# A change to a kernel

A Trainium2 kernel in raw Bass. Each change is traced through the code before it is run; then its result is given, and at the end why.

## The inputs

From the reference program:

~~~python
kernel_name = 'mk_xattn_ffn_d1_seqx_r8_d59c8d'
~~~

The reference program's inputs, by name, type and shape:

~~~text
x: float32 [64, 64, 256]
ctx_1024: float32 [64, 64, 128]
fside_BxSx2_0: float32 [64, 64, 2]
L0_xattn_Wq: float32 [256, 256]
L0_xattn_Wkv: float32 [128, 512]
L0_xattn_Wout: float32 [256, 256]
L0_xattn_bout: float32 [256]
L0_ffn_Wg: float32 [8, 256]
L0_ffn_W1: float32 [8, 176, 256]
L0_ffn_W2: float32 [8, 176, 256]
L0_ffn_W3: float32 [8, 256, 176]
~~~

## The kernel

This version passes the check below. Parts that the changes do not touch are left out, as marked.

~~~python
import math
from contextlib import ExitStack
import numpy as np
import concourse.bass as bass
from concourse import mybir
P = 128
ALU = mybir.AluOpType
ACT = mybir.ActivationFunctionType
F32 = mybir.dt.float32
FR = mybir.dt.float32r
BF16 = mybir.dt.bfloat16
I32 = mybir.dt.int32
U32 = mybir.dt.uint32
AX_X = mybir.AxisListType.X
MAGIC = 1.5 * 2.0 ** 23
EPS = 1e-5
class Turn:
    def __init__(self, i, c, u=2):
        self.i, self.c, self.u = i, c, u
    def plus(self, d):
        return Turn(self.i, self.c + d, self.u)
    def times(self, m, d=0):
        return self.i * (self.u * m) + (self.c * m + d)
# ... lines 24 to 26 left out
    def slot(self, ring):
        return self.c % ring
    def round(self, ring):
        return self.i * (self.u // ring) + self.c // ring
# ... lines 31 to 38 left out
    def within(self, end):
        return not isinstance(self.i, int) or 0 <= self.n < end
def xattn_ffn_kernel(nc, x, ctx_in, pos, Wq, Wkv, Wout, bout, Wg, W1, W2, W3, out):
    B, N, D = x.shape
    CD = ctx_in.shape[2]
    E, H, _ = W1.shape
    TOKENS = B * N
    T = TOKENS // P
    KC = D // P
    HEADS, HD = 32, 8
    RG = 4
    GH = 4
    GW = GH * HD
    TR = 4
    SCALE = float(np.float32(1.0) / np.sqrt(np.float32(HD)))
    HA = 96
    HB = H - HA
    OVER = HA - HB
# ... lines 57 to 62 stand in the diff
    x_rows = x.rearrange("b n d -> (b n) d")
    ctx_rows = ctx_in.rearrange("b n d -> (b n) d")
# ... lines 65 to 68 left out
    with ExitStack() as es:
        def sb(name, shape, dt=F32):
            return es.enter_context(nc.sbuf_tensor(name, shape, dt))
# ... lines 72 to 104 stand in the diff
        seen = sb("seen", [P, E], BF16)
# ... lines 106 to 112 stand in the diff
        mask32 = sb("mask32", [P, 32])
        mask = sb("mask", [P, GH])
        ones_pair = sb("ones_pair", [P, 2, 32])
        bout_sb = sb("bout_sb", [P, D])
# ... lines 117 to 119 left out
        cos_t = sb("cos_t", [P, T, 4])
        sin_t = sb("sin_t", [P, T, 2, 4])
        iota_e = sb("iota_e", [P, E])
        iota_ei = sb("iota_ei", [P, E], I32)
        region = sb("region", [P, E])
        dest_i = sb("dest_i", [P, T, 2], I32)
        dest = sb("dest", [P, T, 2])
# ... lines 127 to 138 stand in the diff
        w3_raw = sb("w3_raw", [P, KC, E, H])
        w3_hi = sb("w3_hi", [HA, E, 2, D], FR)
        cntf = sb("cntf", [1, E])
# ... lines 142 to 160 left out
        wdiff = sb("wdiff", [P, T])
# ... lines 162 to 164 left out
        with ExitStack() as attention:
            def early(name, shape):
                return attention.enter_context(nc.sbuf_tensor(name, shape, F32))
            late = early("late", [P, 6144])
            mid = early("mid", [P, 4096])
            xT = early("xT", [P, TR, 3 * P])
# ... lines 171 to 176 left out
        rope_b, rot = mid[:, 3072:3584], mid[:, 3584:4096]
# ... lines 178 to 186 left out
        w_in = sem("w_in")
# ... lines 188 to 195 left out
        rope_tables = sem("rope_tables")
        wt_done = sem("wt_done")
# ... lines 198 to 218 stand in the diff
        spare_in = sem("spare_in")
        cnt_done, cnt_i_done, tab_step, row_done, pad_in, pad2_in = (
            sem(s) for s in ("cnt_done", "cnt_i_done", "tab_step", "row_done", "pad_in", "pad2_in"))
# ... lines 222 to 228 left out
        wdiff_done, wexp_done, wtop_done = sem("wdiff_done"), sem("wexp_done"), sem("wtop_done")
        wg_done, wg_sb, w3_zero = sem("wg_done"), sem("wg_sb"), sem("w3_zero")
# ... lines 231 to 243 stand in the diff
        y_half = rope_a[:].rearrange("p (a d) -> p a d", a=2)
        def weight_bank(n):
# ... lines 246 to 259 left out
        def is_first(t, ahead):
            return isinstance(t.i, int) and t.c == -ahead
# ... lines 262 to 271 left out
        def wait_past(eng, semaphore, value):
            if not (isinstance(value, int) and value <= 0):
                eng.wait_ge(semaphore, value)
        def pipeline(body):
            def do(stage, t, *args):
                if t.within(T):
                    stage(t, *args)
            for c in range(-6, T + 4):
                body(do, Turn(0, c, TR))
        def blocks(eng, body, after, prepare=None):
            def do(stage, b):
                if b.within(NBLK):
                    stage(b)
# ... lines 285 to 311 left out
        def upto(value):
            return min(value, T) if isinstance(value, int) else value
# ... lines 314 to 316 left out
        def _(sp):
            def load_tile(t):
                wait_past(sp, xb_done, t.n - 1)
                wait_past(sp, xT_done, t.n - 1)
# ... lines 321 to 333 stand in the diff
                if c == 4:
                    sp.dma_start(w12b[:], W1[:, P:H, :].rearrange("e h d -> h e d")).then_inc(wf1_in, 16)
# ... lines 336 to 366 left out
            def load_block(b):
# ... lines 368 to 371 left out
                row = sp.value_load(row_i[0:1, bass.ds(b.n, 1)], min_val=0, max_val=E * RC + (SPARE - 1) * P)
# ... lines 373 to 390 left out
        def _(pool):
# ... lines 392 to 406 left out
            nc.gpsimd.iota(dest_i[:], [[P, T], [TOKENS, 2]], base=0, channel_multiplier=1).then_inc(pool_const, 1)
            nc.gpsimd.iota(iota_ei[:], [[1, E]], base=0, channel_multiplier=0).then_inc(pool_const, 1)
# ... lines 409 to 448 stand in the diff
                for c in range(KC):
                    nc.gpsimd.tensor_tensor(
                        km[:, c], kqT[:, t.par, KC + c].rearrange("p (b k) -> p b k", b=2).unsqueeze(2).broadcast_to(
                            [P, 2, GH, N]),
                        mask[:].unsqueeze(1).unsqueeze(3).broadcast_to([P, 2, GH, N]), ALU.mult).then_inc(km_done, 1)
            def scatter(t):
                pool.wait_ge(slot_done, t.n + 1)
                pool.wait_ge(x2c_done, t.n + 1)
                pool.wait_ge(rank_done, upto(t.n + 2))
                for k in range(2):
                    nc.gpsimd.indirect_dma_start(
                        routed[:, :], bass.IndirectOffsetOnAxis(ap=slots[:, t.slot(TR), k:k + 1], axis=0),
# ... lines 461 to 473 stand in the diff
                wait_past(pool, y_out[b.slot(RB)], b.round(RB) * 16)
# ... lines 475 to 493 left out
        def _(dve):
            V = nc.vector
            def stats_of_x(t):
                dve.wait_ge(in_tile[t.par], t.half * 32 + 32)
                wait_past(dve, mv1_done, t.n)
# ... lines 499 to 521 stand in the diff
                    V.tensor_reduce(negmax[:, t.par, 16 * half:16 * half + 16],
                                    ps_s[:, 1024 * half:1024 * half + 1024].rearrange("p (h k) -> p h k", k=N),
                                    AX_X, ALU.max, negate=True).then_inc(max_done, 1)
            def invert_sums(t):
                dve.wait_ge(pv_done, t.times(2, 2))
                wait_past(dve, norm_done, t.n)
                V.reciprocal(rden[:], ps_nd[:, D:2 * D]).then_inc(rden_done, 1)
            def normalise_attn(t):
                dve.wait_ge(rden_done, t.n + 1)
                wait_past(dve, out_done, t.n)
                V.tensor_tensor(attnT[:], ps_nd[:, 0:D], rden[:], ALU.mult).then_inc(norm_done, 1)
            def row(t):
                return xres[:, bass.ds(t.n, 1), :].rearrange("p a d -> p (a d)")
# ... lines 535 to 557 stand in the diff
                                idx8[:, 0:2].unsqueeze(2).broadcast_to([P, 2, E]), ALU.is_equal).then_inc(route_step, 1)
            def join_choices(t):
                dve.wait_ge(route_step, t.times(4, 3))
                wait_past(dve, rank_done, t.n)
                V.tensor_tensor(chosen[:], onehot[:, 0, :], onehot[:, 1, :], ALU.add).then_inc(top_done, 1)
# ... lines 563 to 569 stand in the diff
                V.tensor_tensor(place2[:], onehot[:], place[:].unsqueeze(1).broadcast_to([P, 2, E]), ALU.mult)\
                    .then_inc(route_step, 1)
            def set_slots(t):
                dve.wait_ge(route_step, t.times(4, 4))
                with nc.allow_low_precision(reason="sums of one row number and zeros"):
                    V.tensor_reduce(slots[:, t.slot(TR), :], place2[:], AX_X, ALU.add).then_inc(slot_done, 1)
            steps = [0]
            def step(ins):
                steps[0] += 1
                ins.then_inc(dve_step, 1)
                dve.wait_ge(dve_step, steps[0])
# ... lines 581 to 589 left out
            dve.wait_ge(pool_const, N_POOL_CONST)
            V.tensor_reduce(mask[:], mask32[:].rearrange("p (a h) -> p h a", h=GH), AX_X, ALU.add)\
                .then_inc(dve_const, 1)
            step(V.tensor_copy(iota_e[:], iota_ei[:]))
            V.tensor_scalar(region[:], iota_e[:], float(RC), None, ALU.mult).then_inc(dve_const, 1)
# ... lines 595 to 600 stand in the diff
                        for i in range(2):
                            ins = V.tensor_copy(
                                into.rearrange("p (c r i x m) -> p c r i x m", c=2, r=RG, i=2, m=4)[:, c, :, i]
                                .rearrange("p r (y z) m -> p r y z m", y=2),
                                raw.rearrange("p (r y c z m i) -> p r y c z m i", r=RG, y=2, c=2, z=2, i=2)[
# ... lines 606 to 612 stand in the diff
                    .then_inc(wqk_ready, 1)
# ... lines 614 to 625 left out
            def split_weights(which):
                for n in which:
                    if n == 0:
                        dve.wait_ge(pv_done, 2 * T)
                    dve.wait_ge(wt_hi, n + 1)
                    hi, lo, ps = weight_copy(n)
# ... lines 632 to 650 stand in the diff
                do(mean_of_x, t.plus(5))
                if is_first(t, 5):
# ... lines 653 to 656 left out
            dve.wait_ge(cnt_done, 1)
            tabs = [0]
            def tab(ins):
# ... lines 660 to 666 stand in the diff
            tab(V.tensor_scalar(nblk2[:], nblk[:], MAGIC, None, ALU.subtract))
            V.tensor_scalar(skip[:], nblk2[:], -float(P), float(RC), ALU.mult, ALU.add)
# ... lines 669 to 673 left out
            tab(V.tensor_reduce(blk_first[:], ended_n[:], AX_X, ALU.add))
            tab(V.scalar_tensor_tensor(blk_row[:], jrow[:], float(P), blk_first[:], ALU.mult, ALU.add))
# ... lines 676 to 682 stand in the diff
                V.tensor_tensor(gated[:, b.par, :], act_h[:, b.par, :], ps_h[b.par][:, H:2 * H], ALU.mult)\
# ... lines 684 to 728 left out
        def _(act):
            S = nc.scalar
            def copy_xT(t):
                act.wait_ge(xT_done, t.n + 1)
                wait_past(act, v_done, t.n - TR + 1)
                S.activation(xT[:, t.slot(TR)], ps_tr[:, 0:3 * P], ACT.Copy).then_inc(xT_sb, 1)
            def copy_v(t):
                act.wait_ge(v_done, t.n + 1)
                wait_past(act, pv_done, t.times(2, -2))
                for c in range(2):
# ... lines 739 to 745 stand in the diff
                act.wait_ge(kqT_done, t.n + 1)
                wait_past(act, st_done, t.times(2, -3))
                S.activation(kqT[:, t.par].rearrange("p x n -> p (x n)"), ps_tr[:], ACT.Copy).then_inc(kqT_sb, 1)
            def mask_queries(t):
                act.wait_ge(kqT_sb, t.n + 1)
                wait_past(act, st_done, t.times(2, -3))
                for h in range(GH):
                    ins = S.activation(qm[:, t.par, :, :, h, :],
                                       kqT[:, t.par, 0:KC].rearrange("p c (b k) -> p c b k", b=2), ACT.Copy,
                                       scale=mask[:, h:h + 1])
                ins.then_inc(qm_done, 1)
            def copy_mT(t):
                act.wait_ge(mT_done, t.n + 1)
                wait_past(act, ms_in, t.times(16 * RG, -16 * RG))
                S.activation(mT[:, t.par, :], ps_tr[0:HEADS, 0:P], ACT.Copy).then_inc(mT_sb, 1)
            def exponential(t, half):
                act.wait_ge(st_done, t.times(2, half + 1))
                wait_past(act, pv_done, t.times(2, half - 1))
# ... lines 764 to 782 stand in the diff
                for n in which:
                    act.wait_ge(wt_done, n + 1)
                    hi, _, ps = weight_copy(n)
                    S.activation(hi, ps, ACT.Copy).then_inc(wt_hi, 1)
            def sines():
                act.wait_ge(rope_tables, 1)
                af = ang[:].rearrange("p a t c h -> p a t (c h)")
                S.activation(sin_t[:, :, 0, :], af[:, 0], ACT.Sin, scale=-1.0).then_inc(rope_tables, 1)
                S.activation(sin_t[:, :, 1, :], af[:, 0], ACT.Sin).then_inc(rope_tables, 1)
# ... lines 792 to 803 stand in the diff
                weights(t, 0)
# ... lines 805 to 808 left out
                weights(t, 1)
# ... lines 810 to 816 stand in the diff
            pad_experts(act, E // 2, pad2_in)
# ... lines 818 to 846 left out
        def _(pe):
            M = nc.tensor
            def transpose_x(t):
                pe.wait_ge(xn_done, t.n + 1)
                pe.wait_ge(in_tile[t.par], t.half * 32 + 32)
                wait_past(pe, xT_sb, t.n)
                wait_past(pe, kqT_sb, t.n - 1)
# ... lines 854 to 874 stand in the diff
            def transpose_kq(t):
                pe.wait_ge(rot_done, t.n + 1)
                pe.wait_ge(xT_sb, upto(t.n + 2))
                wait_past(pe, mT_sb, t.n)
# ... lines 879 to 892 left out
            def transpose_max(t):
# ... lines 894 to 900 stand in the diff
                pe.wait_ge(max_done, upto2(t.times(2, 4)))
# ... lines 902 to 910 left out
                for r in range(RG):
                    row = slice(32 * r, 32 * r + 1)
# ... lines 913 to 917 left out
                        ins.then_inc(st_done, 1)
# ... lines 919 to 927 stand in the diff
                        for j in range(4):
# ... lines 929 to 932 left out
                for q in range(2):
                    for j in range(4):
                        r, y = 2 * c + j // 2, j % 2
                        ins = M.matmul(ps_nd[32 * j:32 * j + 32, D + c * P:D + (c + 1) * P], ones_pair[:, q, :],
                                       probs[:, r, :, 2 * y + q, :], start=(q == 0), stop=(q == 1))
# ... lines 938 to 969 stand in the diff
                for n in which:
                    kind, e, c = weight_bank(n)
                    if n == 0:
                        pe.wait_ge(exp_done, 2 * T)
# ... lines 974 to 986 left out
                    else:
                        M.transpose(ps[:, 0:P], w12a[:, e, c * P:(c + 1) * P], ident[:])
                        ins = M.transpose(ps[:, P:H], w12b[:, e, c * P:(c + 1) * P], ident[0:H - P, 0:H - P])
# ... lines 990 to 1026 stand in the diff
                for c in range(KC):
                    ins = M.transpose(ps_tr[:, c * P:(c + 1) * P], xb[:, b.slot(RB), c * P:(c + 1) * P], ident[:])
# ... lines 1029 to 1094 left out
~~~

## The check

Each version is built for the chip and then run in the instruction-level simulator with its race detector on. The run must end, and the outputs must be finite and agree with the reference within bounds. A version can fail by a data race, a semaphore race, a deadlock, NaN or inf, wrong values, a read of memory that it has not written, or a refusal by the build. The simulator fills memory that was never written with NaN and refuses most reads of bytes that still belong to an earlier tile. The race detector takes semaphore waits and drains, with what follows from them, as order. Queue order serves between TensorE's matmuls and transposes, except in the row-tile case below; on another engine it does not order a compute instruction's write after an earlier compute instruction's read, whatever the distance. It also counts as data races, when nothing orders them, two engines on one PSUM bank and 32-partition quadrant, reads included; two matmuls from different row tiles of one tiling mode into one bank and quadrant; and two Pool instructions in which different Q7 cores both read or both write the same 16 partitions, the cores being counted from each operand's start partition. A wait on an engine's compute instruction covers its earlier compute instructions. Most reads of SBUF or PSUM bytes last written under another tensor's name are refused, padding included.

## Change 1, to the kernel above

~~~diff
--- before.py
+++ after.py
@@ -57,6 +57,7 @@
     RC = TOKENS + P
     NBLK = 2 * TOKENS // P + E - 1
     SPARE = E - 1
+    NPAIR = T + 6
     RW = D + 1
     NOWHERE = 1 << 20
     assert N == 64 and P == 2 * N and T % 8 == 0 and CD == P and D == 2 * P
@@ -72,33 +73,37 @@
         def sem(name):
             return es.enter_context(nc.semaphore(name))
         ps_s = es.enter_context(nc.psum_tensor("logit_banks", [P, RG * 512], F32))
-        banks = [ps_s[:, n * 512:(n + 1) * 512] for n in range(RG)] + [
-            es.enter_context(nc.psum_tensor(f"bank{n}", [P, 512], F32)) for n in range(RG, 8)]
-        ps_qk, ps_vo, ps_nd, ps_tr = banks[4:8]
+        ps_qkv = es.enter_context(nc.psum_tensor("qkv_banks", [P, 1024], F32))
+        ps_nd = es.enter_context(nc.psum_tensor("bank6", [P, 512], F32))
+        ps_tr = es.enter_context(nc.psum_tensor("bank7", [P, 512], F32))
+        banks = [ps_s[:, n * 512:(n + 1) * 512] for n in range(RG)] + [ps_qkv[:, 0:512], ps_qkv[:, 512:1024],
+                                                                       ps_nd, ps_tr]
+        ps_q, ps_a, ps_rank = ps_qkv[:, 0:D], ps_qkv[:, D:D + E], ps_qkv[:, D + E:D + 2 * E]
+        ps_k, ps_v = ps_qkv[:, 512:768], ps_qkv[:, 768:1024]
         xres = sb("xres", [P, T, D])
         exp_i = sb("exp_i", [1, NBLK], I32)
         x_sb = sb("x_sb", [P, 2, D])
         ctx_sb = sb("ctx_sb", [P, 2, CD])
         xn = sb("xn", [P, 2, D])
         stats = sb("stats", [P, 2, 6])
-        mv1 = sb("mv1", [P, 2, 2])
-        rstd1 = sb("rstd1", [P, 2])
-        mv2 = sb("mv2", [P, 2, 2])
-        rstd2 = sb("rstd2", [P, 2])
-        var_eps1 = sb("var_eps1", [P, 1])
-        var_eps2 = sb("var_eps2", [P, 1])
-        minus_half = sb("minus_half", [P, 1])
+        mv = sb("mv", [P, NPAIR, 2, 2])
+        var_eps = sb("var_eps", [P, NPAIR, 2])
+        rstd = sb("rstd", [P, NPAIR, 2])
+        negmean = sb("negmean", [P, NPAIR, 2])
+        bias = sb("bias", [P, NPAIR, 2])
+        std1 = sb("std1", [P, NPAIR])
+        minus_half = sb("minus_half", [P, 2])
         rope_a = sb("rope_a", [P, 512])
         negmax = sb("negmax", [P, 2, HEADS])
         mT = sb("mT", [HEADS, 2, P])
-        negmean1 = sb("negmean1", [P, 2])
-        bias2 = sb("bias2", [P, 2])
         ones_row = sb("ones_row", [P, N])
         rden = sb("rden", [P, D])
         attnT = sb("attnT", [P, D])
         xs = sb("xs", [P, TR, 2, RW])
-        x2T = sb("x2T", [P, D])
-        top8 = sb("top8", [P, 8])
+        gate_x = sb("gate_x", [P, TR + 1, E])
+        gate_s = sb("gate_s", [P, E])
+        gate_b = sb("gate_b", [P, E])
+        top8 = sb("top8", [P, T, 8])
         idx8 = sb("idx8", [P, 8], U32)
         onehot = sb("onehot", [P, 2, E])
         chosen = sb("chosen", [P, E], BF16)
@@ -106,7 +111,6 @@
         place = sb("place", [P, E])
         place2 = sb("place2", [P, 2, E])
         slots = sb("slots", [P, TR, 2], I32)
-        topv = sb("topv", [P, T, 2])
         ident = sb("ident", [P, P])
         tri = sb("tri", [P, P], BF16)
         ones_bf = sb("ones_bf", [P, P], BF16)
@@ -127,12 +131,14 @@
         pad_row = sb("pad_row", [P, RW])
         wq_raw = sb("wq_raw", [P, KC, D])
         wkv_raw = sb("wkv_raw", [P, 2 * D])
-        wq_p = sb("wq_p", [P, KC, D])
+        wq_p = sb("wq_p", [P, KC, D + E])
         wk_p = sb("wk_p", [P, D])
         wv_p = sb("wv_p", [P, 2, P])
-        wout_sb = sb("wout_sb", [P, KC, D])
+        wout_sb = sb("wout_sb", [P, KC, D + E])
         wg_raw = sb("wg_raw", [E, D])
-        wgT = sb("wgT", [P, KC, E])
+        wg_sum = sb("wg_sum", [E, 1])
+        wg_mean = sb("wg_mean", [E, 1])
+        wg_c = sb("wg_c", [E, D])
         w12a = sb("w12a", [P, E, D])
         w12b = sb("w12b", [H - P, E, D])
         w12_hi = sb("w12_hi", [P, E, KC, 2 * H], FR)
@@ -198,21 +204,22 @@
         waits_over = sem("waits_over")
         wt_hi = sem("wt_hi")
         wt_sb = sem("wt_sb")
-        stats1_done, mv1_done, rstd1_done, xn_done, xb_done = (
-            sem(s) for s in ("stats1_done", "mv1_done", "rstd1_done", "xn_done", "xb_done"))
-        eps1_done, eps2_done = sem("eps1_done"), sem("eps2_done")
+        stats1_done, mv1_done, xn_done, xb_done = (sem(s) for s in ("stats1_done", "mv1_done", "xn_done", "xb_done"))
+        eps_done, rstd_done, negmean_done, bias_done, std_done = (
+            sem(s) for s in ("eps_done", "rstd_done", "negmean_done", "bias_done", "std_done"))
         xT_done, xT_sb, qk_done, v_done, v_sb = (sem(s) for s in ("xT_done", "xT_sb", "qk_done", "v_done", "v_sb"))
         rope_done, rot_done = sem("rope_done"), sem("rot_done")
         kqT_done, kqT_sb, km_done, qm_done = (sem(s) for s in ("kqT_done", "kqT_sb", "km_done", "qm_done"))
         s_done, max_done, mT_done, mT_sb, ms_in, st_done, exp_done, pv_done = (
             sem(s) for s in ("s_done", "max_done", "mT_done", "mT_sb", "ms_in", "st_done", "exp_done", "pv_done"))
-        negmean1_done, bias2_done = sem("negmean1_done"), sem("bias2_done")
+        gate_x_done, gate_done = sem("gate_x_done"), sem("gate_done")
+        wg_in, wg_centred, wout_T, wout_T_sb, bout_T, bout_T_sb, gate_w, gate_w_sb = (
+            sem(s) for s in ("wg_in", "wg_centred", "wout_T", "wout_T_sb", "bout_T", "bout_T_sb", "gate_w", "gate_w_sb"))
         rden_done, norm_done, out_done, x1_done = (sem(s) for s in ("rden_done", "norm_done", "out_done", "x1_done"))
-        stats2_done, mv2_done, rstd2_done, x2n_done = (
-            sem(s) for s in ("stats2_done", "mv2_done", "rstd2_done", "x2n_done"))
+        stats2_done, mv2_done = sem("stats2_done"), sem("mv2_done")
         x2c_done = sem("x2c_done")
-        x2T_done, x2T_sb, gate_done, top_done, rank_done, rank_read, slot_done = (
-            sem(s) for s in ("x2T_done", "x2T_sb", "gate_done", "top_done", "rank_done", "rank_read", "slot_done"))
+        top_done, rank_done, rank_read, slot_done = (
+            sem(s) for s in ("top_done", "rank_done", "rank_read", "slot_done"))
         route_step = sem("route_step")
         chosen_done = sem("chosen_done")
         scattered = [sem(f"scattered{n}") for n in range(TR)]
@@ -231,13 +238,14 @@
         y_back = [sem(f"y_back{n}") for n in range(4)]
         half_done, o_done = sem("half_done"), sem("o_done")
         o_stored = [sem(f"o_stored{n}") for n in range(4)]
-        N_POOL_CONST, N_DVE_CONST, N_W = 9, 9, 3
+        N_POOL_CONST, N_DVE_CONST, N_W = 9, 9, 2
         NWT = 2 * E * KC + E
         SLOT_BANKS = (0, 4, 4, 0, 4, 4, 0, 0, 4, 4, 0, 0)
         NWA = sum(SLOT_BANKS)
         NWB = NWT - 10
         wt_banks = [banks[0], banks[1], banks[2], banks[3]]
         ps_h, ps_y, ps_hT = banks[0:2], banks[2:4], banks[4:6]
+        woutT, boutT = late[:, 0:512], late[:, 512:768]
         y_sb = w12a[:, 0:RB, :]
         y_in = mid[:].rearrange("p (v k a d) -> p v k a d", v=4, k=2, a=2)
         o_sb = late[:, 0:2048].rearrange("p (v a d) -> p v a d", v=4, a=2)
@@ -321,13 +329,13 @@
                 sp.dma_start(x_sb[:, t.par, :], x_rows[bass.ds(t.times(P), P), :]).then_inc(in_tile[t.par], 16)
                 sp.dma_start(ctx_sb[:, t.par, :], ctx_rows[bass.ds(t.times(P), P), :]).then_inc(in_tile[t.par], 16)
             load_tile(Turn(0, 0, TR))
+            sp.dma_start(wg_raw[:], Wg).then_inc(wg_in, 16)
             sp.dma_start(wq_raw[:], Wq.rearrange("(c p) n -> p c n", p=P)).then_inc(wqk_in, 16)
             sp.dma_start(wkv_raw[:], Wkv).then_inc(wqk_in, 16)
             sp.dma_start(pos_sb[:], pos_rows).then_inc(pos_in, 16)
             load_tile(Turn(0, 1, TR))
             sp.dma_start(bout_sb[:], bout.rearrange("(a n) -> a n", a=1).broadcast_to([P, D])).then_inc(w_in, 16)
-            sp.dma_start(wout_sb[:], Wout.rearrange("(c p) n -> p c n", p=P)).then_inc(w_in, 16)
-            sp.dma_start(wg_raw[:], Wg).then_inc(w_in, 16)
+            sp.dma_start(wout_sb[:, :, 0:D], Wout.rearrange("(c p) n -> p c n", p=P)).then_inc(w_in, 16)
             def load_ffn(c):
                 if c == 2:
                     sp.dma_start(w12a[:], W1[:, 0:P, :].rearrange("e h d -> h e d")).then_inc(wf1_in, 16)
@@ -409,40 +417,37 @@
             nc.gpsimd.iota(jrow_i[:], [[1, NBLK]], base=0, channel_multiplier=0).then_inc(pool_const, 1)
             nc.gpsimd.memset(pad_row[:, D:RW], float(NOWHERE)).then_inc(pool_const, 1)
             nc.gpsimd.memset(onesrow[:], 1.0).then_inc(pool_const, 1)
-            def rstd_of_x(t):
-                pool.wait_ge(mv1_done, t.n + 1)
-                wait_past(pool, rstd1_done, t.n)
-                nc.gpsimd.tensor_scalar(var_eps1[:], mv1[:, t.par, 1:2], EPS, None, ALU.add).then_inc(eps1_done, 1)
-                pool.wait_ge(eps1_done, t.n + 1)
-                wait_past(pool, xn_done, t.n - 1)
-                nc.gpsimd.tensor_tensor(rstd1[:, t.par:t.par + 1], var_eps1[:], minus_half[:], ALU.pow)\
-                    .then_inc(rstd1_done, 1)
-                nc.gpsimd.tensor_scalar(negmean1[:, t.par:t.par + 1], mv1[:, t.par, 0:1], -1.0, None, ALU.mult)\
-                    .then_inc(negmean1_done, 1)
-            def rstd_of_x1(t):
-                pool.wait_ge(mv2_done, t.n + 1)
-                wait_past(pool, rstd2_done, t.n)
-                nc.gpsimd.tensor_scalar(var_eps2[:], mv2[:, t.par, 1:2], EPS, None, ALU.add).then_inc(eps2_done, 1)
-                pool.wait_ge(eps2_done, t.n + 1)
-                wait_past(pool, x2c_done, t.n - 1)
-                nc.gpsimd.tensor_tensor(rstd2[:, t.par:t.par + 1], var_eps2[:], minus_half[:], ALU.pow)\
-                    .then_inc(rstd2_done, 1)
-                pool.wait_ge(rstd2_done, t.n + 1)
-                nc.gpsimd.tensor_scalar(bias2[:, t.par:t.par + 1], mv2[:, t.par, 0:1], rstd2[:, t.par:t.par + 1],
-                                        -1.0, ALU.mult, ALU.mult).then_inc(bias2_done, 1)
+            def pair(t):
+                j = t.c + 4
+                kinds = slice(0 if t.plus(4).within(T) else 1, 2 if t.plus(-2).within(T) else 1)
+                if kinds.start == 0:
+                    pool.wait_ge(mv1_done, t.n + 5)
+                if kinds.stop == 2:
+                    pool.wait_ge(mv2_done, t.n - 1)
+                nc.gpsimd.tensor_scalar(var_eps[:, j, kinds], mv[:, j, kinds, 1], EPS, None, ALU.add)\
+                    .then_inc(eps_done, 1)
+                nc.gpsimd.tensor_scalar(negmean[:, j, kinds], mv[:, j, kinds, 0], -1.0, None, ALU.mult)\
+                    .then_inc(negmean_done, 1)
+                pool.wait_ge(eps_done, j + 1)
+                nc.gpsimd.tensor_tensor(rstd[:, j, kinds], var_eps[:, j, kinds], minus_half[:, kinds], ALU.pow)\
+                    .then_inc(rstd_done, 1)
+                pool.wait_ge(rstd_done, j + 1)
+                if kinds.start == 0:
+                    nc.gpsimd.tensor_tensor(std1[:, j:j + 1], var_eps[:, j, 0:1], rstd[:, j, 0:1], ALU.mult)\
+                        .then_inc(std_done, 1)
+                if kinds.stop == 2:
+                    pool.wait_ge(negmean_done, j + 1)
+                    nc.gpsimd.tensor_tensor(bias[:, j, 1:2], negmean[:, j, 1:2], rstd[:, j, 1:2], ALU.mult)\
+                        .then_inc(bias_done, 1)
             def normalise_x(t):
-                pool.wait_ge(negmean1_done, t.n + 1)
+                pool.wait_ge(negmean_done, t.n + 1)
                 wait_past(pool, xT_done, t.n - 1)
-                nc.gpsimd.tensor_scalar(xn[:, t.par, :], x_sb[:, t.par, :], negmean1[:, t.par:t.par + 1],
-                                        rstd1[:, t.par:t.par + 1], ALU.add, ALU.mult).then_inc(xn_done, 1)
+                nc.gpsimd.tensor_scalar(xn[:, t.par, :], x_sb[:, t.par, :], negmean[:, t.n, 0:1],
+                                        rstd[:, t.n, 0:1], ALU.add, ALU.mult).then_inc(xn_done, 1)
             def add_bias(t):
                 pool.wait_ge(w_in, 16 * N_W)
                 nc.gpsimd.tensor_tensor(xres[:, bass.ds(t.n, 1), :].rearrange("p a d -> p (a d)"),
                                         x_sb[:, t.par, :], bout_sb[:], ALU.add).then_inc(xb_done, 1)
-            def rotate(t):
-                pool.wait_ge(rope_done, t.n + 1)
-                wait_past(pool, kqT_done, t.n)
-                nc.gpsimd.tensor_tensor(rot[:], rope_a[:], rope_b[:], ALU.add).then_inc(rot_done, 1)
             def mask_keys(t):
                 pool.wait_ge(kqT_sb, t.n + 1)
                 wait_past(pool, s_done, t.n)
@@ -461,13 +466,12 @@
                         xs[:, t.slot(TR), k, :], None).then_inc(scattered[t.slot(TR)], 16)
             pool.wait_ge(dve_const, N_DVE_CONST)
             def body(do, t):
-                do(rstd_of_x1, t.plus(-2))
-                do(rstd_of_x, t.plus(4))
+                if t.plus(4).within(T) or t.plus(-2).within(T):
+                    pair(t)
                 do(normalise_x, t.plus(4))
                 do(add_bias, t.plus(4))
-                do(scatter, t.plus(-4))
+                do(scatter, t.plus(-3))
                 do(mask_keys, t.plus(2))
-                do(rotate, t.plus(3))
             pipeline(body)
             def take_dest(b):
                 pool.wait_ge(blk_in[b.slot(RB)], b.round(RB) * 16 + 16)
@@ -499,23 +503,36 @@
                 V.bn_stats(stats[:, 0, :], x_sb[:, t.par, :]).then_inc(stats1_done, 1)
             def mean_of_x(t):
                 dve.wait_ge(stats1_done, t.n + 1)
-                wait_past(dve, xn_done, t.n - 1)
-                V.bn_aggr(mv1[:, t.par, :], stats[:, 0, :]).then_inc(mv1_done, 1)
+                V.bn_aggr(mv[:, t.n, 0, :], stats[:, 0, :]).then_inc(mv1_done, 1)
             def rope(t):
                 dve.wait_ge(qk_done, t.n + 1)
                 if is_first(t, 0):
                     dve.wait_ge(rope_tables, 4)
+                wait_past(dve, v_sb, t.n - 1)
                 wait_past(dve, rot_done, t.n)
-                cos = cos_t[:, bass.ds(t.n, 1), :].rearrange("p a c -> p (a c)")
-                V.tensor_tensor(rope_a[:].rearrange("p (s c) -> p s c", c=4),
-                                ps_qk[:].rearrange("p (s c) -> p s c", c=4),
-                                cos.unsqueeze(1).broadcast_to([P, P, 4]), ALU.mult)
+                cos = cos_t[:, t.n, :]
+                qk = ps_qkv[:].rearrange("p (x f) -> p x f", x=2)[:, :, 0:D]
+                V.tensor_tensor(rope_a[:].rearrange("p (x s c) -> p x s c", x=2, c=4),
+                                qk.rearrange("p x (s c) -> p x s c", c=4),
+                                cos.unsqueeze(1).unsqueeze(1).broadcast_to([P, 2, D // 4, 4]), ALU.mult)
                 for i in range(2):
-                    sn = sin_t[:, bass.ds(t.n, 1), i, :].rearrange("p a c -> p (a c)")
-                    o = rope_b.rearrange("p (s i h c) -> p s i h c", s=4 * RG, i=2, c=4)[:, :, i]
-                    q = ps_qk[:].rearrange("p (s i h c) -> p s i h c", s=4 * RG, i=2, c=4)[:, :, 1 - i]
-                    ins = V.tensor_tensor(o, q, sn.unsqueeze(1).unsqueeze(1).broadcast_to([P, 4 * RG, GH, 4]), ALU.mult)
+                    sn = sin_t[:, t.n, i, :]
+                    o = rope_b.rearrange("p (x s i h c) -> p x s i h c", x=2, s=2 * RG, i=2, c=4)[:, :, :, i]
+                    q = qk.rearrange("p x (s i h c) -> p x s i h c", s=2 * RG, i=2, c=4)[:, :, :, 1 - i]
+                    for x in range(2):
+                        ins = V.tensor_tensor(
+                            o[:, x], q[:, x],
+                            sn.unsqueeze(1).unsqueeze(1).broadcast_to([P, 2 * RG, GH, 4]), ALU.mult)
                 ins.then_inc(rope_done, 1)
+            def keep_gate(t):
+                dve.wait_ge(std_done, t.n + 1)
+                dve.wait_ge(gate_w_sb, 2)
+                V.scalar_tensor_tensor(gate_x[:, t.slot(TR + 1), :], ps_a, std1[:, t.n:t.n + 1], gate_b[:],
+                                       ALU.mult, ALU.add).then_inc(gate_x_done, 1)
+            def rotate(t):
+                dve.wait_ge(rope_done, t.n + 1)
+                wait_past(dve, kqT_done, t.n)
+                V.tensor_tensor(rot[:], rope_a[:], rope_b[:], ALU.add).then_inc(rot_done, 1)
             def peak(t):
                 dve.wait_ge(s_done, t.n + 1)
                 for half in range(2):
@@ -535,23 +552,25 @@
             def residual(t):
                 dve.wait_ge(out_done, t.n + 1)
                 dve.wait_ge(xb_done, t.n + 1)
-                V.tensor_tensor(row(t), ps_vo[:, 0:D], row(t), ALU.add).then_inc(x1_done, 1)
+                V.tensor_tensor(row(t), ps_nd[:, 0:D], row(t), ALU.add).then_inc(x1_done, 1)
+            def scores(t):
+                dve.wait_ge(gate_x_done, t.n + 1)
+                V.tensor_tensor(gate_s[:], ps_nd[:, D:D + E], gate_x[:, t.slot(TR + 1), :], ALU.add)\
+                    .then_inc(gate_done, 1)
             def stats_of_x1(t):
                 dve.wait_ge(x1_done, t.n + 1)
                 wait_past(dve, mv2_done, t.n)
                 V.bn_stats(stats[:, 1, :], row(t)).then_inc(stats2_done, 1)
             def mean_of_x1(t):
                 dve.wait_ge(stats2_done, t.n + 1)
-                wait_past(dve, bias2_done, t.n - 1)
-                V.bn_aggr(mv2[:, t.par, :], stats[:, 1, :]).then_inc(mv2_done, 1)
+                V.bn_aggr(mv[:, t.n + 6, 1, :], stats[:, 1, :]).then_inc(mv2_done, 1)
             def best_scores(t):
                 dve.wait_ge(gate_done, t.n + 1)
                 wait_past(dve, slot_done, t.n)
-                V.max(top8[:], ps_qk[:, 0:E]).then_inc(route_step, 1)
+                V.max(top8[:, t.n, :], gate_s[:]).then_inc(route_step, 1)
             def best_experts(t):
                 dve.wait_ge(route_step, t.times(4, 1))
-                V.max_index(idx8[:], top8[:], ps_qk[:, 0:E]).then_inc(route_step, 1)
-                V.tensor_copy(topv[:, bass.ds(t.n, 1), :].rearrange("p a k -> p (a k)"), top8[:, 0:2])
+                V.max_index(idx8[:], top8[:, t.n, :], gate_s[:]).then_inc(route_step, 1)
             def mark_choices(t):
                 dve.wait_ge(route_step, t.times(4, 2))
                 V.tensor_tensor(onehot[:], iota_e[:].unsqueeze(1).broadcast_to([P, 2, E]),
@@ -563,7 +582,7 @@
             def place_tokens(t):
                 dve.wait_ge(rank_done, t.n + 1)
                 wait_past(dve, chosen_done, t.n)
-                V.tensor_tensor(place[:], ps_qk[:, E:2 * E], region[:], ALU.add).then_inc(rank_read, 1)
+                V.tensor_tensor(place[:], ps_rank, region[:], ALU.add).then_inc(rank_read, 1)
                 V.tensor_tensor(seen[:], seen[:], chosen[:], ALU.add).then_inc(chosen_done, 1)
             def select_places(t):
                 dve.wait_ge(rank_read, t.n + 1)
@@ -595,6 +614,10 @@
             V.tensor_copy(jrow[:], jrow_i[:]).then_inc(dve_const, 1)
             V.tensor_copy(dest[:], dest_i[:]).then_inc(dve_const, 1)
             def prepare():
+                dve.wait_ge(wg_in, 16)
+                step(V.tensor_reduce(wg_sum[:], wg_raw[:], AX_X, ALU.add))
+                step(V.tensor_scalar(wg_mean[:], wg_sum[:], -1.0 / D, None, ALU.mult))
+                V.tensor_scalar(wg_c[:], wg_raw[:], wg_mean[:, 0:1], None, ALU.add).then_inc(wg_centred, 1)
                 dve.wait_ge(wqk_in, 32)
                 def by_head(into, raw):
                     for c in range(2):
@@ -606,7 +629,7 @@
                                     :, :, :, c, :, :, i])
                     ins.then_inc(wqk_ready, 1)
                 for c in range(KC):
-                    by_head(wq_p[:, c], wq_raw[:, c])
+                    by_head(wq_p[:, c, 0:D], wq_raw[:, c])
                 by_head(wk_p[:], wkv_raw[:, 0:D])
                 V.tensor_copy(wv_p[:].rearrange("p c (y x) -> p y c x", x=2 * HD),
                               wkv_raw[:, D:2 * D].rearrange("p (y c x) -> p y c x", c=2, x=2 * HD))\
@@ -632,19 +655,22 @@
                     V.tensor_tensor(lo, ps, hi.bitcast(F32), ALU.subtract).then_inc(wt_sb, 1)
             def body(do, t):
                 do(peak, t.plus(1))
-                do(best_scores, t.plus(-3))
-                do(best_experts, t.plus(-3))
-                do(mark_choices, t.plus(-3))
-                do(join_choices, t.plus(-3))
+                do(best_scores, t.plus(-2))
+                do(best_experts, t.plus(-2))
+                do(mark_choices, t.plus(-2))
+                do(join_choices, t.plus(-2))
                 weights(t, 0)
                 do(invert_sums, t.plus(-1))
                 do(normalise_attn, t.plus(-1))
-                do(place_tokens, t.plus(-3))
-                do(select_places, t.plus(-3))
+                do(place_tokens, t.plus(-2))
+                do(select_places, t.plus(-2))
                 weights(t, 1)
-                do(set_slots, t.plus(-3))
+                do(set_slots, t.plus(-2))
                 do(rope, t.plus(3))
+                do(keep_gate, t.plus(3))
+                do(rotate, t.plus(3))
                 do(residual, t.plus(-1))
+                do(scores, t.plus(-1))
                 do(stats_of_x1, t.plus(-1))
                 do(stats_of_x, t.plus(5))
                 do(mean_of_x1, t.plus(-1))
@@ -660,7 +686,7 @@
                 tabs[0] += 1
                 ins.then_inc(tab_step, 1)
                 dve.wait_ge(tab_step, tabs[0])
-            tab(V.tensor_copy(cntf[:], ps_vo[0:1, 0:E]))
+            tab(V.tensor_copy(cntf[:], ps_k[0:1, 0:E]))
             V.tensor_copy(cnt_i[:], cntf[:]).then_inc(cnt_i_done, 1)
             tab(V.tensor_scalar(nblk[:], cntf[:], 1.0 / P, (P - 1) / P - 0.5 + 0.5 / P, ALU.mult, ALU.add))
             tab(V.tensor_scalar(nblk[:], nblk[:], MAGIC, None, ALU.add))
@@ -676,7 +702,8 @@
             V.tensor_copy(row_i[:], blk_row[:]).then_inc(row_done, 1)
             tab(V.tensor_reduce(blk_exp[:], ended[:], AX_X, ALU.add))
             tab(V.tensor_scalar(exp_i[:], blk_exp[:], float(E - 1), None, ALU.min))
-            V.tensor_tensor(wdiff[:], topv[:, :, 1], topv[:, :, 0], ALU.subtract).then_inc(wdiff_done, 1)
+            tab(V.tensor_tensor(wdiff[:], top8[:, :, 1], top8[:, :, 0], ALU.subtract))
+            V.tensor_tensor(wdiff[:], wdiff[:], rstd[:, 6:6 + T, 1], ALU.mult).then_inc(wdiff_done, 1)
             def gate(b):
                 dve.wait_ge(silu_done, b.n + 1)
                 wait_past(dve, hT_done, b.n - 1)
@@ -739,7 +766,7 @@
                     into = vst[64 * c:64 * c + 64, t.par].rearrange("p (j q) c -> p j q c", q=2)
                     for q in range(2):
                         ins = S.activation(into[:, :, q, 16 * c + 8 * q:16 * c + 8 * q + 8],
-                                           ps_vo[64 * c:64 * c + 64, D:2 * D].rearrange(
+                                           ps_v[64 * c:64 * c + 64, :].rearrange(
                                                "p (j q d) -> p j q d", q=2, d=HD)[:, :, q], ACT.Copy)
                 ins.then_inc(v_sb, 1)
             def copy_kqT(t):
@@ -764,19 +791,15 @@
                 S.activation(pT[:, 1024 * half:1024 * half + 1024], ps_s[:, 1024 * half:1024 * half + 1024], ACT.Exp,
                              scale=SCALE).then_inc(exp_done, 1)
             def normalise_x1(t):
-                act.wait_ge(bias2_done, t.n + 1)
+                act.wait_ge(bias_done, t.n + 1)
                 wait_past(act, scattered[t.slot(TR)], t.round(TR) * 32)
                 row = xres[:, bass.ds(t.n, 1), :].rearrange("p a d -> p (a d)")
                 for k in range(2):
-                    S.activation(xs[:, t.slot(TR), k, 0:D], row, ACT.Identity, bias=bias2[:, t.par:t.par + 1],
-                                 scale=rstd2[:, t.par:t.par + 1]).then_inc(x2n_done, 1)
+                    S.activation(xs[:, t.slot(TR), k, 0:D], row, ACT.Identity, bias=bias[:, t.n + 6, 1:2],
+                                 scale=rstd[:, t.n + 6, 1:2])
                 S.activation(xs[:, t.slot(TR), :, D:RW],
                              dest[:, bass.ds(t.n, 1), :].rearrange("p a k -> p (a k)").unsqueeze(2), ACT.Copy)\
                     .then_inc(x2c_done, 1)
-            def copy_x2T(t):
-                act.wait_ge(x2T_done, t.n + 1)
-                wait_past(act, gate_done, t.n)
-                S.activation(x2T[:], ps_tr[:, 0:D], ACT.Copy).then_inc(x2T_sb, 1)
             def weights(t, slot):
                 copy_weights(banks_of(t, slot))
             def copy_weights(which):
@@ -792,12 +815,23 @@
                 S.activation(cos_t[:], af[:, 1], ACT.Sin).then_inc(rope_tables, 1)
             def copy_wg():
                 act.wait_ge(wg_done, 1)
-                S.activation(wgT[:], ps_nd[:, 0:KC * E].rearrange("p (c e) -> p c e", c=KC), ACT.Copy)\
+                S.activation(wq_p[:, :, D:D + E], ps_nd[:, 0:KC * E].rearrange("p (c e) -> p c e", c=KC), ACT.Copy)\
                     .then_inc(wg_sb, 1)
+            def copy_gate_weights():
+                act.wait_ge(wout_T, 1)
+                S.activation(woutT, ps_nd[:], ACT.Copy).then_inc(wout_T_sb, 1)
+                act.wait_ge(bout_T, 1)
+                S.activation(boutT, ps_nd[:, 0:D], ACT.Copy).then_inc(bout_T_sb, 1)
+                act.wait_ge(gate_w, 1)
+                S.activation(wout_sb[:, :, D:D + E], ps_nd[:, D:D + 2 * E].rearrange("p (c e) -> p c e", c=KC), ACT.Copy)\
+                    .then_inc(gate_w_sb, 1)
+                S.activation(gate_b[:], ps_nd[:, D + 2 * E:D + 3 * E], ACT.Copy).then_inc(gate_w_sb, 1)
             act.wait_ge(dve_const, N_DVE_CONST)
             def body(do, t):
-                if is_first(t, 0):
+                if is_first(t, 4):
                     copy_wg()
+                if is_first(t, 3):
+                    copy_gate_weights()
                 do(mask_queries, t.plus(1))
                 do(normalise_x1, t.plus(-2))
                 do(copy_mT, t.plus(1))
@@ -810,7 +844,6 @@
                 do(copy_xT, t.plus(4))
                 if is_first(t, 4):
                     sines()
-                do(copy_x2T, t.plus(-2))
                 weights(t, 2)
                 weights(t, 3)
             pipeline(body)
@@ -854,21 +887,27 @@
                 for c in range(KC):
                     M.transpose(ps_tr[:, c * P:(c + 1) * P], xn[:, t.par, c * P:(c + 1) * P], ident[:])
                 M.transpose(ps_tr[:, D:D + P], ctx_sb[:, t.par, :], ident[:]).then_inc(xT_done, 1)
-            def project_qk(t):
+            def project_k(t):
                 pe.wait_ge(xT_sb, t.n + 1)
                 wait_past(pe, rope_done, t.n)
-                wait_past(pe, rank_read, t.n - 5)
+                wait_past(pe, v_sb, t.n - 2)
+                M.matmul(ps_k, xT[:, t.slot(TR), D:D + P], wk_p[:], start=True, stop=True)
+            def project_q(t):
+                pe.wait_ge(xT_sb, t.n + 1)
+                wait_past(pe, rope_done, t.n)
+                wait_past(pe, gate_x_done, t.n)
+                wait_past(pe, rank_read, t.n - 4)
                 for c in range(KC):
-                    M.matmul(ps_qk[:, 0:D], xT[:, t.slot(TR), c * P:(c + 1) * P], wq_p[:, c, :],
-                             start=(c == 0), stop=(c == KC - 1))
-                M.matmul(ps_qk[:, D:2 * D], xT[:, t.slot(TR), D:D + P], wk_p[:], start=True, stop=True)\
-                    .then_inc(qk_done, 1)
+                    ins = M.matmul(ps_qkv[:, 0:D + E], xT[:, t.slot(TR), c * P:(c + 1) * P], wq_p[:, c, :],
+                                   start=(c == 0), stop=(c == KC - 1))
+                ins.then_inc(qk_done, 1)
             def project_v(t):
+                pe.wait_ge(xT_sb, t.n + 1)
                 wait_past(pe, v_sb, t.n)
-                wait_past(pe, x1_done, t.n - 2)
+                pe.wait_ge(rope_done, upto(t.n + 2))
                 for b in range(2):
                     for c in range(2):
-                        ins = M.matmul(ps_vo[64 * c:64 * c + 64, D + b * P:D + (b + 1) * P],
+                        ins = M.matmul(ps_v[64 * c:64 * c + 64, b * P:(b + 1) * P],
                                        xT[:, t.slot(TR), D + 64 * b:D + 64 * b + 64], wv_p[:, c, :],
                                        start=True, stop=True)
                 ins.then_inc(v_done, 1)
@@ -894,7 +933,6 @@
                 pe.wait_ge(max_done, t.times(2, 2))
                 pe.wait_ge(xT_sb, upto(t.n + 3))
                 pe.wait_ge(kqT_sb, t.n + 1)
-                wait_past(pe, x2T_sb, t.n - 3)
                 M.transpose(ps_tr[0:HEADS, 0:P], negmax[:, t.par, :], ident[:]).then_inc(mT_done, 1)
             def shifted_logits(t):
                 pe.wait_ge(qm_done, t.n + 1)
@@ -919,9 +957,10 @@
             def attend(t, c):
                 pe.wait_ge(exp_done, t.times(2, c + 1))
                 if c == 0:
-                    pe.wait_ge(wg_sb, 1)
                     pe.wait_ge(v_sb, t.n + 1)
-                    wait_past(pe, norm_done, t.n)
+                    pe.wait_ge(gate_w_sb, 2)
+                    wait_past(pe, x1_done, t.n)
+                    wait_past(pe, gate_done, t.n)
                 probs = pT.rearrange("p (r b h k) -> p r b h k", r=RG, b=2, k=N)
                 for b in range(2):
                     for q in range(2):
@@ -938,32 +977,17 @@
                 ins.then_inc(pv_done, 1)
             def project_out(t):
                 pe.wait_ge(norm_done, t.n + 1)
-                pe.wait_ge(v_sb, upto(t.n + 3))
                 for c in range(KC):
-                    ins = M.matmul(ps_vo[:, 0:D], attnT[:, c * P:(c + 1) * P], wout_sb[:, c, :],
+                    ins = M.matmul(ps_nd[:, 0:D + E], attnT[:, c * P:(c + 1) * P], wout_sb[:, c, :],
                                    start=(c == 0), stop=(c == KC - 1))
                 ins.then_inc(out_done, 1)
-            def transpose_x1(t):
-                pe.wait_ge(x2n_done, t.times(2, 1))
-                pe.wait_ge(mT_sb, upto(t.n + 4))
-                pe.wait_ge(kqT_sb, upto(t.n + 5))
-                pe.wait_ge(xT_sb, upto(t.n + 7))
-                for c in range(KC):
-                    ins = M.transpose(ps_tr[:, c * P:(c + 1) * P], xs[:, t.slot(TR), 0, c * P:(c + 1) * P], ident[:])
-                ins.then_inc(x2T_done, 1)
-            def score(t):
-                pe.wait_ge(x2T_sb, t.n + 1)
-                pe.wait_ge(rope_done, upto(t.n + 6))
-                wait_past(pe, rank_read, t.n)
-                for c in range(KC):
-                    ins = M.matmul(ps_qk[:, 0:E], x2T[:, c * P:(c + 1) * P], wgT[:, c, :],
-                                   start=(c == 0), stop=(c == KC - 1))
-                ins.then_inc(gate_done, 1)
             def rank(t):
                 pe.wait_ge(top_done, t.n + 1)
                 wait_past(pe, chosen_done, t.n)
-                M.matmul(ps_qk[:, E:2 * E], tri[:], chosen[:], start=True, stop=False)
-                M.matmul(ps_qk[:, E:2 * E], ones_bf[:], seen[:], start=False, stop=True).then_inc(rank_done, 1)
+                pe.wait_ge(rope_done, upto(t.n + 5))
+                pe.wait_ge(gate_x_done, upto(t.n + 5))
+                M.matmul(ps_rank, tri[:], chosen[:], start=True, stop=False)
+                M.matmul(ps_rank, ones_bf[:], seen[:], start=False, stop=True).then_inc(rank_done, 1)
             def weights(t, slot):
                 transpose_weights(banks_of(t, slot))
             def transpose_weights(which):
@@ -990,37 +1014,59 @@
                     ins.then_inc(wt_done, 1)
             pe.wait_ge(pool_const, N_POOL_CONST)
             def transpose_wg():
+                pe.wait_ge(wg_centred, 1)
+                for c in range(KC):
+                    ins = M.transpose(ps_nd[:, c * E:(c + 1) * E], wg_c[:, c * P:(c + 1) * P], ident[0:E, 0:E])
+                ins.then_inc(wg_done, 1)
+            def make_gate_weights():
+                pe.wait_ge(wg_sb, 1)
                 pe.wait_ge(w_in, 16 * N_W)
-                for c in range(KC):
-                    ins = M.transpose(ps_nd[:, c * E:(c + 1) * E], wg_raw[:, c * P:(c + 1) * P], ident[0:E, 0:E])
-                ins.then_inc(wg_done, 1)
+                for d in range(KC):
+                    for f in range(KC):
+                        ins = M.transpose(ps_nd[:, d * D + f * P:d * D + (f + 1) * P], wout_sb[:, f, d * P:(d + 1) * P],
+                                          ident[:])
+                ins.then_inc(wout_T, 1)
+                pe.wait_ge(wout_T_sb, 1)
+                for d in range(KC):
+                    ins = M.transpose(ps_nd[:, d * P:(d + 1) * P], bout_sb[:, d * P:(d + 1) * P], ident[:])
+                ins.then_inc(bout_T, 1)
+                pe.wait_ge(bout_T_sb, 1)
+                for f in range(KC):
+                    for d in range(KC):
+                        M.matmul(ps_nd[:, D + f * E:D + (f + 1) * E], woutT[:, d * D + f * P:d * D + (f + 1) * P],
+                                 wq_p[:, d, D:D + E], start=(d == 0), stop=(d == KC - 1))
+                for d in range(KC):
+                    ins = M.matmul(ps_nd[:, D + 2 * E:D + 3 * E], boutT[:, d * P:(d + 1) * P], wq_p[:, d, D:D + E],
+                                   start=(d == 0), stop=(d == KC - 1))
+                ins.then_inc(gate_w, 1)
             pe.wait_ge(dve_const, N_DVE_CONST)
             def body(do, t):
+                if is_first(t, 4):
+                    transpose_wg()
                 if is_first(t, 3):
                     pe.wait_ge(wqk_ready, KC + 2)
-                if is_first(t, 0):
-                    transpose_wg()
                 do(logits, t.plus(1))
-                do(score, t.plus(-3))
                 do(attend, t.plus(-1), 0)
                 do(attend, t.plus(-1), 1)
                 weights(t, 0)
                 do(transpose_max, t.plus(1))
                 do(shifted_logits, t)
-                do(rank, t.plus(-3))
+                do(rank, t.plus(-2))
                 weights(t, 1)
                 do(transpose_kq, t.plus(2))
+                do(project_k, t.plus(3))
                 do(project_v, t.plus(1))
-                do(project_qk, t.plus(3))
+                do(project_q, t.plus(3))
+                if is_first(t, 3):
+                    make_gate_weights()
                 do(project_out, t.plus(-1))
                 weights(t, 2)
                 do(transpose_x, t.plus(4))
-                do(transpose_x1, t.plus(-2))
                 weights(t, 3)
             pipeline(body)
             pe.wait_ge(chosen_done, T)
             pe.wait_ge(x1_done, T)
-            M.matmul(ps_vo[:, 0:E], ones_bf[:], seen[:], start=True, stop=True).then_inc(cnt_done, 1)
+            M.matmul(ps_k[:, 0:E], ones_bf[:], seen[:], start=True, stop=True).then_inc(cnt_done, 1)
             def transpose_block(b):
                 pe.wait_ge(blk_in[b.slot(RB)], b.round(RB) * 16 + 16)
                 wait_past(pe, bT_sb, b.n)
~~~

### Trace

**Step 1. Hunks in diff order.**
- NPAIR = T + 6 is new.
- Banks 4 and 5 become one tensor, ps_qkv: q 0:256, gate part ps_a, ps_rank (bank 4); k, v (bank 5). ps_nd is bank 6.
- mv, var_eps, rstd, negmean, bias get one entry per pair; gate_x (ring of 5), gate_s, gate_b are new; x2T and topv go; top8 is per tile.
- wq_p and wout_sb widen to D+E; wgT goes; wg_sum, wg_mean, wg_c are new.
- Semaphores: x2n_done, x2T_done, x2T_sb go; gate_x_done and the gate-weight set arrive. N_W becomes 2; woutT and boutT lie in late[:, 0:768].
- SP: wg_raw is loaded early under wg_in.
- Pool: pair replaces two functions; rotate leaves; scatter moves to t-3.
- DVE: rope over two banks, keep_gate, rotate, scores; routing moves to t-2; wdiff is scaled by rstd.
- ACT: new weight copies; copy_x2T goes.
- PE: project_k, project_q, make_gate_weights; score and transpose_x1 go.

**Step 2. Pair indices.** `j = t.c + 4`. At c=-4, j=0 with kinds 0:1. At c=2, j=6 with kinds 0:2, whose second kind is tile 0, so x1 tile n sits at n+6. At c=T+1, j=T+5, the last of NPAIR. T is a multiple of 8, so no pair is skipped and `eps_done, j + 1` counts exactly. mv1_done needs c+5 for tile c+4; mv2_done needs c-1 for tile c-2. std1 and bias follow waits on rstd_done and negmean_done. Each entry is written once per kind, so no reuse hazard remains.

**Step 3. Gate algebra.** wg_c is Wg minus its row mean. The q product gives rstd1·(x-mean)·Wg_c; times std1 = var_eps·rstd that is x·Wg_c. woutT chunk (d,f) holds Wout[f,d] transposed, and two matmuls over d give Wout·Wg_cᵀ per f. boutT has equal columns, so gate_b is the same on each token. The sum is x1·Wg_c, which differs from the old scores by the positive factor rstd2. The top two stay, and wdiff is multiplied by rstd2. The values agree.

**Step 4. Start-up.** DVE's prepare increments wg_centred; PE at c=-4 transposes; ACT at c=-4 runs copy_wg and then copy_xT(0). project_q(0) waits xT_sb 1, a later ACT instruction than copy_wg, so the extra wq_p columns are written. At c=-3 make_gate_weights follows project_q(0); keep_gate(0) waits gate_w_sb 2, and nothing in that chain waits on keep_gate. w_in gets two DMAs, 32 = 16·2. ps_nd alternates PE and ACT through wout_T_sb and bout_T_sb. What else lies in late[:, 0:768] is left out.

**Step 5. Bank 4.** project_q(c+3) waits rope_done c+3, gate_x_done c+3, rank_read c-1, which covers place_tokens(c-2). rank(c-2) waits rope_done and gate_x_done c+3 and chosen_done c-2. Every PE write follows the DVE reads.

**Step 6. Bank 5.** Can copy_v on ACT meet rope on DVE? rope(c+3) waits v_sb c+2, so copy_v(c+1) has ended; project_v(c+1) waits rope_done c+3 before giving ACT new data. qk_done is incremented after project_v in PE order. Closed. The rope operands collapse to legal patterns: the sine parts are split by x into [8,4,4].

**Step 7. ps_nd and gate buffers.** project_out waits norm_done; attend(t) waits x1_done and gate_done t. gate_s is rewritten by scores(c-1) after mark_choices(c-2) has waited for max_index. gate_x slot (c+3)%5 was read by scores(c-2), and best_scores(c-2) waits gate_done c-1 first.

**Step 8. slots.** Ring of 4: `V.tensor_reduce(slots[:, t.slot(TR), :], ...)` for tile t rewrites what the indirect DMAs of scatter(t-4) take as offsets. set_slots itself waits only on route_step. Which wait orders it after those DMAs?

In the old code gate_done(t) followed x2T(t), which followed x2n_done(t), and normalise_x1(t) waits `scattered[t.slot(TR)], t.round(TR) * 32`, the completion of scatter(t-4). The removed score and transpose_x1 carried that chain. Now gate_done(t) is incremented by DVE's scores, with no ACT normalise_x1(t) before it.

First reuse: set_slots(4) in DVE turn 6 against scatter(0), issued in Pool turn 3. normalise_x1(4), which waits for scattered[0] = 32, is in ACT turn 6. Does DVE depend on ACT turn 6 before set_slots(4)? rank(4) in PE turn 6 follows attend(5), transpose_max(7), shifted_logits(6). Their waits are exp of tile 5, v_sb 6, xT_sb 10, kqT_sb 8, qm_done 7: all ACT turn 5. Exponential(5) cannot be later, because copy_mT(7) in ACT turn 6 waits on transpose_max(7), which follows attend(5). rope(8) in DVE turn 5 waits v_sb 7, copy_v(6), again ACT turn 5, where normalise_x1(3) has slot 3. rope(9), which reaches ACT turn 6, comes after set_slots(4). The chain is one turn short.

**Step 9. Is it a DMA read?** The Trainium skill says SWDGE descriptors are made on Pool cores, and that the completion semaphore is the ordering an author has. If the offset read belongs to the DMA, scattered[0] orders it, and no such wait reaches DVE in time. If it belongs to the Pool instruction alone, km_done of a later turn, through logits and peak, would cover it. The weight slots could add ACT waits, but n = 0 waits `pv_done, 2 * T`, so they come only near the end.

**Step 10. wdiff.** `rstd[:, 6:6 + T, 1]` is written by Pool up to turn T+1. DVE's shown waits on Pool are std_done, which ends at turn T-5, and cnt_done, which rests on DVE's own counts. Only wt_hi could order it: ACT's weight copies after normalise_x1(T-1), which waits bias_done T. The mapping of the slot schedule to turns and lines 653 to 656 are left out, but weights in the last turns would probably close it.

**Step 11. Rest.** scatter(c-3) waits rank_done c-1, given in PE turn c and independent of that Pool turn: no cycle. A DVE turn waits on nothing that needs a later DVE stage. Space grows by a few KiB; no total can be formed.

**Step 12. Weighing.** Values, banks and start-up hold. The loss of the scattered chain before set_slots is the leading fault, with the wdiff read of rstd as a second possible unordered access. Both would show as a data race. The forecast is a data race on slots, with doubt over how the offset read is attributed.

Verdict before the run: it fails with a data race (chance of passing: 40 in 100).

### Result

The version failed with a data race.

~~~text
RaceCondition: Single-core race (core 0)
WRITE(slots) without proper synchronization with prior op READ(slots) that updates scattered0 to 16, but this WRITE only waited on scattered0 >= 0.
Prior Instruction I-1131 :  PL DMACopy out=[dt.float32@routed_rows_set:[[257, 34688], [1, 257]]] in=[dt.float32@xs_set:[[2056, 128], [1, 257]], dt.int32@slots_set:[[8, 128], [1, 1]], R[Pool_last_index_1129]] queue=qPoolDynamic mode=Copy oob_is_err=True cce_op=AluOpType.bypass single_packet=False ant_dge_precooked=False  update:S[scattered0]+=16
Current Instruction I-2615 : DVE TensorReduce wait:S[route_step]>=20 out=[dt.int32@slots_set:[[8, 128], [1, 2]]] in=[dt.float32@place2_set:[[16, 128], [8, 2], [1, 8]]] op=AluOpType.add axis=AxisListType.X  update:S[slot_done]++1
~~~

## Trying a fix

Step 8 found it: `route_step>=20` marks I-2615 as `set_slots(4)`, rewriting `slots` slot 0, which I-1131 of `scatter(0)` reads; `scattered0 >= 0` is the missing wait. It needs both DMAs, 32, waited for there. Step 10's `rstd` read gets its own wait too.

~~~diff
--- before.py
+++ after.py
@@ -591,4 +591,5 @@
             def set_slots(t):
                 dve.wait_ge(route_step, t.times(4, 4))
+                wait_past(dve, scattered[t.slot(TR)], t.round(TR) * 32)
                 with nc.allow_low_precision(reason="sums of one row number and zeros"):
                     V.tensor_reduce(slots[:, t.slot(TR), :], place2[:], AX_X, ALU.add).then_inc(slot_done, 1)
@@ -704,4 +705,5 @@
             tab(V.tensor_scalar(exp_i[:], blk_exp[:], float(E - 1), None, ALU.min))
             tab(V.tensor_tensor(wdiff[:], top8[:, :, 1], top8[:, :, 0], ALU.subtract))
+            dve.wait_ge(rstd_done, NPAIR)
             V.tensor_tensor(wdiff[:], wdiff[:], rstd[:, 6:6 + T, 1], ALU.mult).then_inc(wdiff_done, 1)
             def gate(b):
~~~

The wait counts 32 per round, both DMAs of `scatter(t-4)`. That scatter sits in Pool turn t-1, `set_slots(t)` in DVE turn t+2, and the next increments follow `slot_done`, so neither deadlock nor semaphore race arises. `rstd_done` ends at exactly NPAIR, since `pair` runs T + 6 times. No space is added. The remaining risk is a later fault in left-out lines, such as other uses of `late`; passing is likely. Chance of passing: 80 in 100.

The patched version passed the check.

The run confirms the cure: the reuse of `slots` now waits for both DMAs. The patched version was not run on a chip. The try took the `rstd_done` wait from step 10, which leans on left-out lines. "`scattered0 >= 0` is the missing wait" is false: that is the level DVE had; 32 was missing.

## Why change 1 failed

The deciding rule comes from the message: the offset read belongs to the DMA and lasts until its semaphore update. The Trainium skill's DMA page likewise gives the completion semaphore as the ordering an author has. Before the change, `best_scores` had this order indirectly, through gate_done and the stages behind it. Whether a chip would be harmed is unclear: the run does not show when a chip reads the offsets, and the overwrite comes turns later.

The trace in hindsight. The forecast was right, and step 8 decided it.
Step 8 has one false placing: "all ACT turn 5" includes v_sb 6, which is copy_v(5); by the step's own copy_v(6) in turn 5, that is turn 4. The conclusion stands.
Step 10 is false in "DVE's shown waits on Pool are std_done" and cnt_done: `residual` waits xb_done and the setup waits pool_const, both Pool's, while cnt_done is PE's. xb_done ends at Pool turn T-5, so it does not cover the last rstd.
Step 9's open attribution is settled by the message: the DMA holds the read. The patched version gave the wdiff read a wait of its own. Step 4 is false in "What else lies in late[:, 0:768] is left out": the diff prints `o_sb` on `late[:, 0:2048]`. Any other use of that range, and step 10's weight slots, rested on left-out lines.

To carry over. When a change removes a stage, list what its semaphores ordered indirectly; a ring that feeds offsets to an indirect DMA needs that DMA's completion to reach the engine that rewrites the slot.
